# A change to a kernel

A Trainium2 kernel in raw Bass. Each change is traced through the code before it is run; then its result is given, and at the end why.

## The inputs

From the reference program:

~~~python
kernel_name = 'mk_adaln_d2_jaxref_r8_c1f089'
~~~

The reference program's inputs, by name, type and shape:

~~~text
L0_attn_x: float32 [4, 1024, 128]
L0_attn_Wq: float32 [128, 128]
L0_attn_Wk: float32 [128, 128]
L0_attn_Wv: float32 [128, 128]
L0_attn_Wo: float32 [128, 128]
L0_attn_bo: float32 [128]
L0_attn_rel_emb: float32 [32, 16]
L0_ffn_Wg: float32 [8, 128]
L0_ffn_W1: float32 [8, 256, 128]
L0_ffn_b1: float32 [8, 256]
L0_ffn_A1: float32 [8, 16, 128]
L0_ffn_B1: float32 [8, 256, 16]
L0_ffn_W2: float32 [8, 128, 256]
L0_ffn_b2: float32 [8, 128]
L0_ffn_A2: float32 [8, 16, 256]
L0_ffn_B2: float32 [8, 128, 16]
L0_ffn_W3: float32 [8, 256, 128]
L0_ffn_b3: float32 [8, 256]
L0_ffn_A3: float32 [8, 16, 128]
L0_ffn_B3: float32 [8, 256, 16]
L0_c: float32 [4, 128]
L0_wmod: float32 [128, 768]
L1_attn_Wq: float32 [128, 1024]
L1_attn_Wk: float32 [128, 1024]
L1_attn_Wv: float32 [128, 1024]
L1_attn_Wr: float32 [1024, 128]
L1_ffn_wqkv: float32 [2, 128, 1536]
L1_ffn_q_scale: float32 [2, 64]
L1_ffn_k_scale: float32 [2, 64]
L1_ffn_wo: float32 [2, 512, 128]
L1_ffn_ln_g: float32 [2, 128]
L1_ffn_ln_b: float32 [2, 128]
L1_ffn_w1: float32 [2, 128, 682]
L1_ffn_b1: float32 [2, 682]
L1_ffn_w2: float32 [2, 341, 128]
L1_ffn_b2: float32 [2, 128]
L1_c: float32 [4, 128]
L1_wmod: float32 [128, 768]
~~~

## The kernel

This version passes the check below. Parts that the changes do not touch are left out, as marked.

~~~python
import math
from contextlib import ExitStack
import numpy as np
import concourse.bass as bass
from concourse import mybir
F32 = mybir.dt.float32
F32R = mybir.dt.float32r
BF16 = mybir.dt.bfloat16
U32 = mybir.dt.uint32
ALU = mybir.AluOpType
ACT = mybir.ActivationFunctionType
AX = mybir.AxisListType.X
ds = bass.ds
P = 128
BATCH, SEQ, DIM = 4, 1024, 128
TOKENS = BATCH * SEQ
TILES = TOKENS // P
TB = SEQ // P
BANK = 512
HEADS = 16
PAIRS = BATCH * HEADS // 2
# ... lines 22 to 25 left out
LDEPTH, LHEADS, LDH, LWIN = 2, 8, 64, 64
# ... lines 27 to 41 left out
def rotary_tables():
    half = np.arange(0, LDH, 2, dtype=np.float32)
    inv = (1.0 / 10000.0 ** (half / LDH)).astype(np.float32)
    t = np.arange(SEQ, dtype=np.float32)
    f = (t[:, None] * inv[None, :]).astype(np.float32)
    f = np.concatenate([f, f], -1)
    base = ((half + 0.4 * LDH) / (1.4 * LDH)).astype(np.float32)
    power = ((t - SEQ // 2) / float(LWIN // 2)).astype(np.float32)
# ... lines 50 to 53 left out
    return np.stack([c * s, n * s, c / s, n / s]).astype(np.float32)
# ... lines 55 to 60 left out
    def sb(name, shape, dt=F32):
        return ctx.enter_context(nc.sbuf_tensor(name, shape, dt))
# ... lines 63 to 68 left out
def kept(nc, stage_sems, name):
    stage_sems.append(nc.alloc_semaphore(name))
# ... lines 71 to 74 left out
def setup(nc, g):
    stage_sems = []
    with ExitStack() as ctx:
        ctx.callback(give_back, nc, stage_sems)
        def sb(name, shape, dt=F32):
            return ctx.enter_context(nc.sbuf_tensor(name, shape, dt))
        def sem(name):
            return kept(nc, stage_sems, name)
# ... lines 83 to 100 left out
        with nc.Block() as block:
# ... lines 102 to 121 left out
            def _(act):
                act.wait_ge(loaded, 144)
                act.activation(silu_c[:], cT[:], ACT.Silu).then_inc(silu_done, 1)
                for n in range(FLIPS):
                    act.wait_ge(flip_mm, n + 1)
                    act.activation(g.toeplitz_all[:, 2 * n:2 * n + 2, :].rearrange("p h j -> p (h j)"), g.ps[:, 5 + n % 2, :],
                                   ACT.Copy).then_inc(flip_out, 1)
            @block.tensor
            def _(pe):
# ... lines 131 to 134 left out
                for l in range(2):
                    for j in range(6):
                        col = (l * 6 + j) * BATCH
                        mm = pe.matmul(g.ps[:, 0, col:col + BATCH], wmod[:, l, j * DIM:(j + 1) * DIM],
# ... lines 139 to 141 left out
                for l in range(2):
                    for n, j in enumerate((2, 5)):
# ... lines 144 to 182 left out
def norm_modulate(nc, g, layer, which, add_ga_bo=False, shift=False):
    tag = f"n{layer}{which}_"
    stage_sems = []
    with ExitStack() as ctx:
        ctx.callback(give_back, nc, stage_sems)
        def sem(name):
            return kept(nc, stage_sems, tag + name)
# ... lines 190 to 196 left out
        held = sem("held")
        s_cols, c_cols = g.mod_cols[:, layer, 3 * which, :], g.mod_cols[:, layer, 3 * which + 1, :]
        with nc.Block() as block:
            @block.vector
            def _(dve):
                with dve.Fori(0, BATCH) as b:
                    for t in range(TB):
                        last = dve.bn_stats(stats[:, t, :], g.x[:, ds(b * TB + t, 1), :].rearrange("p a d -> p (a d)"))
                    last.then_inc(stats_done, 1)
                    dve.wait_ge(stats_done, b + 1)
                    settle(dve, held)
# ... lines 208 to 216 left out
                    for t in range(TB):
                        last = dve.tensor_scalar(xn[:, t, :], g.x[:, ds(b * TB + t, 1), :].rearrange("p a d -> p (a d)"),
                                                 mv[:, t, 0:1], rstd[:, t:t + 1], ALU.subtract, ALU.mult)
                    last.then_inc(xn_done, 1)
                    if add_ga_bo:
                        dve.wait_ge(xn_done, b + 1)
                        dve.tensor_tensor(g.x[:, ds(b * TB, TB), :], g.x[:, ds(b * TB, TB), :],
                                          g.ga_bo[:, ds(b, 1), :].to_broadcast([P, TB, DIM]), ALU.add)
            @block.scalar
            def _(act):
                with act.Fori(0, BATCH) as b:
# ... lines 228 to 230 left out
                    for half in range(2):
                        for rows in (TOP, LOW) if shift else (slice(0, P),):
                            dst = shifted(g.zA, rows, b, half * BANK, BANK) if shift else \
                                g.hT[:, ds(b * SEQ + half * BANK, BANK)]
                            last = act.activation(dst, g.ps[rows, half, :], ACT.Identity, bias=s_cols[rows, ds(b, 1)],
                                                  scale=c_cols[rows, ds(b, 1)])
# ... lines 237 to 247 left out
def split_project(nc, g):
    stage_sems = []
    with ExitStack() as ctx:
        ctx.callback(give_back, nc, stage_sems)
        def sb(name, shape, dt=F32):
            return ctx.enter_context(nc.sbuf_tensor(name, shape, dt))
        def sem(name):
            return kept(nc, stage_sems, name)
# ... lines 256 to 263 left out
        with nc.Block() as block:
# ... lines 265 to 275 left out
            def _(pe):
                pe.wait_ge(w_in, 16)
                pe.wait_ge(scaled, 1)
                for c in range(CHUNKS):
# ... lines 280 to 287 left out
                    for t in range(4):
                        tok = c * BANK + t * P
                        mm = pe.matmul(g.ps[:, 4 + c % 2, t * P:(t + 1) * P], g.hT[:, tok:tok + P], w[:, 2, :],
# ... lines 291 to 293 left out
            def _(dve):
                dve.wait_ge(w_in, 16)
                dve.tensor_scalar(w[:, 0, :], w[:, 0, :], -float(np.float32(8 ** -0.5)), None, ALU.mult).then_inc(scaled, 1)
                for c in range(CHUNKS):
# ... lines 298 to 303 left out
                    dve.tensor_tensor(rest[:], both, parts[0][:, c % 2], ALU.subtract).then_inc(rest_done, 1)
# ... lines 305 to 307 left out
                    dve.tensor_tensor(parts[2][:, c % 2], rest[:], parts[1][:, c % 2], ALU.subtract).then_inc(part_done, 1)
            @block.scalar
            def _(act):
                for c in range(CHUNKS):
                    act.wait_ge(v_mm, c + 1)
                    act.activation(g.v_all[:, 4 * c:4 * c + 4, :], g.ps[:, 4 + c % 2, :].rearrange("p (t d) -> p t d", t=4),
                                   ACT.Copy).then_inc(v_out, 1)
class Plan:
    JOBS = 2 * PAIRS
    TILES_OF = ((0, 3, 4, 7), (1, 2, 5, 6))
    ORDER = (3, 2, 1, 0)
    def __init__(self, layer):
# ... lines 320 to 326 stand in the diff
            self.index["prep", 0, n] = self.total
            self.total += 1
        for J in range(self.JOBS + 2):
            for s in range(8):
                for kind, job, n in self.items(J, s):
                    self.index[kind, job, n] = self.total
# ... lines 333 to 337 left out
    def width(self, J, i):
        return (self.TILES_OF[J % 2][i] + 1) * P if self.causal else SEQ
# ... lines 340 to 342 left out
    def plains(self, J, u=0):
# ... lines 344 to 354 left out
        return None, None
    def items(self, J, s):
        out = []
        if s == 1 and 0 <= J - 2 < self.JOBS:
# ... lines 359 to 366 stand in the diff
        return f(4 * it + jj)
    per = f(4 * 3 + jj) - f(4 * 2 + jj)
    return it * per + (f(4 * 2 + jj) - 2 * per)
def wait(eng, sem, it, jj, f):
    v = at(it, jj, f)
    if not isinstance(v, int) or v > 0:
        eng.wait_ge(sem, v)
def settle(eng, sem):
    eng.sem_inc(sem, 1)
def turns(eng, plan, turn):
    last = plan.JOBS // 4 - 1
    for jj in range(4):
        turn(0, jj, jj)
    with eng.Fori(1, last) as it:
        for jj in range(4):
            turn(it, jj, 8 + jj)
    for jj in range(6):
# ... lines 384 to 386 left out
def attention(nc, g, layer):
    plan = Plan(layer)
    tag = f"a{layer}_"
# ... lines 390 to 392 left out
    JOBS = plan.JOBS
    stage_sems = []
    with ExitStack() as ctx:
        ctx.callback(give_back, nc, stage_sems)
        def sb(name, shape, dt=F32):
            return ctx.enter_context(nc.sbuf_tensor(tag + name, shape, dt))
        def sem(name):
            return kept(nc, stage_sems, tag + name)
        if layer == 0:
# ... lines 402 to 412 stand in the diff
        w_out_raw = [sb(f"w_out_raw{n}", [P, DIM]) for n in range(2)]
        w_out = [sb(f"w_out{n}", [P, DIM]) for n in range(2)]
        probs = [sb(f"probs{n}", [P, 2, 4, SEQ]) for n in range(2)]
        turned = [[sb(f"turned{h}{n}", [P, BANK]) for n in range(2)] for h in range(2)]
# ... lines 417 to 426 left out
        shared = g.ps[:, 7, :]
# ... lines 428 to 437 left out
        item_done = sem("item_done")
        item_out = sem("item_out")
        w_out_done = sem("w_out_done")
        if layer == 0:
            stack_in = [sem(f"stack_in{n}") for n in range(2)]
            v_done = sem("v_done")
            table_done = sem("table_done")
        else:
            weights_in = sem("weights_in")
# ... lines 447 to 452 stand in the diff
        def unit(u):
            return plan.ORDER[u // 2], u % 2
        with nc.Block() as block:
            @block.sync
            def _(sp):
                if layer == 0:
                    sp.wait_ge(cleared, 1)
                    def pair(it, n):
                        wait(sp, scores_done, it, 2 * n, lambda J: 8 * (J - 2))
                        settle(sp, held["sp"])
                        wait(sp, w_out_done, it, 2 * n, lambda J: J // 2 - 1)
                        settle(sp, held["sp"])
                        tok = (it // 4) * SEQ
                        head = (it % 4) * 4 + 2 * n
                        for slot in range(SLOTS):
                            for a, part, dst in ((0, slot // 3, q_stack[n][0]), (1, slot % 3, k_stack[n])):
                                src = g.qk_dram[part, a, ds(head * 8, 16), ds(tok, SEQ)]
                                sp.dma_start(dst[8 * slot:8 * slot + 8], src.rearrange("(h d) t -> d h t", d=8))\
                                    .then_inc(stack_in[n], 16)
                        for h in range(2):
                            sp.dma_start(w_out_raw[n][32 * h:32 * h + 8, :],
                                         g.w0_out[ds((head + h) * 8, 8), :]).then_inc(stack_in[n], 16)
                    for n in range(2):
                        pair(0, n)
                    with sp.Fori(1, PAIRS // 2) as it:
                        for n in range(2):
                            pair(it, n)
# ... lines 480 to 495 stand in the diff
                    pair(0, 1)
                    with sp.Fori(1, PAIRS // 2) as it:
                        for n in range(2):
                            pair(it, n)
            @block.gpsimd
            def _(pool):
                if layer == 0:
                    zeroed = [q_stack[0][0], q_stack[1][0], k_stack[0], k_stack[1]]
# ... lines 504 to 511 left out
                else:
                    pool.memset(causal_rows[:], 50.0).then_inc(cleared, 1)
                    pool.wait_ge(cleared, 1)
                    pool.affine_select(out=causal_rows[:], in_=causal_rows[:], compare_op=ALU.is_gt, fill=0.0,
                                       base=0, pattern=[[1, SEQ]], channel_multiplier=-1).then_inc(cleared, 1)
                def pair(it, n):
                    b = it // 4
                    if layer == 0:
                        head = (it % 4) * 4 + 2 * n
                        wait(pool, product_done, it, 2 * n, lambda J: plan.step(J - 2))
                        pool.tensor_copy(v[n][:, :, :, 0:8], g.v_all[:, ds(b * TB, TB), ds(head * 8, 16)].rearrange(
                            "p t (h d) -> p t h d", h=2)).then_inc(v_done, 1)
                        wait(pool, min_done, it, 2 * n, lambda J: 8 * (J - 2))
                        pool.tensor_copy(toeplitz[n][:], g.toeplitz_all[:, ds(head, 2), :]).then_inc(table_done, 1)
# ... lines 526 to 537 stand in the diff
                    pool.tensor_tensor(w_out[n][:], raw[:],
                                       g.gate_rows[:, layer, 0, ds(b, 1), :].rearrange("p a d -> p (a d)"),
                                       ALU.mult).then_inc(w_out_done, 1)
                for n in range(2):
                    pair(0, n)
                with pool.Fori(1, PAIRS // 2) as it:
                    for n in range(2):
                        pair(it, n)
            @block.tensor
            def _(pe):
# ... lines 548 to 562 stand in the diff
                    index = lambda J2: plan.index[key[0], J2 + key[1] - J, key[2]]
                    if key[0] == "prep":
                        index = lambda J2: plan.index["prep", J2 // 2 + 1, key[2]]
                    wait(pe, item_out, it, jj, index)
                    if key[0] == "prep":
                        mm = prep(it, jj, J, key)
                    elif key[0] == "r":
                        wait(pe, wide_done, it, jj, lambda J2: J2)
                        for i in range(4):
                            mm = pe.transpose(shared[:, i * P:(i + 1) * P], inv_wide[:, i].rearrange("p h r -> p (h r)"),
                                              g.ident[:])
                    else:
                        lag = J - key[1]
                        wait(pe, out_done, it, jj, lambda J2: J2 - lag + 1)
                        wait(pe, w_out_done, it, jj, lambda J2: (J2 - lag) // 2 + 1)
                        for i in range(4):
                            mm = pe.matmul(shared[:, i * P:(i + 1) * P], out_T[:, i * P:(i + 1) * P],
                                           w_out[key[1] // 2 % 2][:], start=True, stop=True)
                    mm.then_inc(item_done, 1)
                def turn(it, jj, J):
                    n = J // 2 % 2
                    for s in range(8):
                        i, h = unit(s)
                        if J < JOBS:
# ... lines 587 to 593 stand in the diff
                            for k0 in range(0, width, BANK):
                                k1 = min(width, k0 + BANK)
                                for m, q in enumerate(q_stack[n]):
                                    mm = pe.matmul(scores_bank(s)[:, k0:k1], q[:, h, q0:q0 + P], k_stack[n][:, h, k0:k1],
                                                   start=(m == 0), stop=(m == len(q_stack[n]) - 1))
                            mm.then_inc(scores_done, 1)
                        if 0 <= J - 1 < JOBS and s < plan.steps(J - 1):
                            if s == 0:
                                wait(pe, probs_done, it, jj, lambda J2: 8 * J2)
                            for h in range(2):
                                wait(pe, turned_out[h], it, jj, lambda J2: plan.step(J2 - 1) + s)
# ... lines 605 to 608 left out
                        for key in plan.items(J, s):
                            item(it, jj, J, key)
                        job, kt = plan.product(J, s)
                        if job is not None and 0 <= job < JOBS:
                            lag = J - job
                            if kt == 0:
                                wait(pe, out_done, it, jj, lambda J2: J2 - lag)
                                wait(pe, v_done, it, jj, lambda J2: ((J2 - lag) // 2 + 1) * (1 if layer == 0 else 2))
                            off = plan.first(job, kt)
                            for h in range(2):
                                wait(pe, turned_out[h], it, jj, lambda J2: plan.step(J2 - lag) + kt + 1)
# ... lines 620 to 623 left out
                for n in range(plan.prep):
                    if n:
                        pe.wait_ge(item_out, n)
                    prep(0, 0, None, ("prep", 0, n)).then_inc(item_done, 1)
                turns(pe, plan, turn)
            @block.vector
# ... lines 630 to 654 stand in the diff
                        i, h = unit(s)
                        if J < JOBS:
                            n = J // 2 % 2
                            wait(dve, scores_done, it, jj, lambda J2: 8 * J2 + s + 1)
                            width, plain = plan.width(J, i), plan.plain(J, i)
# ... lines 660 to 662 left out
                            if plain:
                                dve.tensor_reduce(plain_min[:, slot:slot + 1], sc[:, 0:plain], AX, ALU.min)\
                                   .then_inc(plain_done, 1)
                                wait(dve, plain_done, it, jj, lambda J2: plan.plains(J2, s + 1))
                                floor = plain_min[:, slot:slot + 1]
                            rest = width - plain
                            if layer == 0:
                                if s == 0:
                                    wait(dve, table_done, it, jj, lambda J2: J2 // 2 + 1)
# ... lines 672 to 676 left out
                            settle(dve, held["dve"])
# ... lines 678 to 680 left out
                        if 0 <= J - 1 < JOBS and s < plan.steps(J - 1):
                            wait(dve, turn_done[0], it, jj, lambda J2: plan.step(J2 - 1) + s + 1)
                            wait(dve, product_done, it, jj, lambda J2: plan.step(J2 - 1) + s - 1)
                            off = plan.first(J - 1, s)
                            dve.tensor_copy(turned[0][s % 2][:, off:], turn_bank[0][:, off:]).then_inc(turned_out[0], 1)
                        if s == 1 and 0 <= J - 1 < JOBS:
                            wait(dve, probs_done, it, jj, lambda J2: 8 * J2)
                            dve.reciprocal(inv_sum[:], row_sum[:, (J - 1) % 2]).then_inc(inv_done, 1)
                            wait(dve, inv_done, it, jj, lambda J2: J2)
                            if not (isinstance(it, int) and J - 2 < 0):
                                wait(dve, item_done, it, jj, lambda J2: plan.index["r", J2 - 2, 0] + 1)
                            dve.tensor_copy(inv_wide[:].rearrange("p i h r -> p i (h r)")[:, :, 0:2 * rows].rearrange(
                                "p i (h r) -> p i h r", h=2),
# ... lines 694 to 701 stand in the diff
                                wait(dve, item_done, it, jj, lambda J2: plan.index["y", J2 - lag, 0] + 1)
                                row = (it * 4 + (jj - lag)) // 16
                                fours = g.x[:, ds(row * TB, TB), :].rearrange("p (a t) d -> p a t d", a=2)
                                mine = fours[:, :, 0:4:3, :] if key[1] % 2 == 0 else fours[:, :, 1:3, :]
                                dve.tensor_tensor(mine, mine, shared.rearrange("p (a t d) -> p a t d", a=2, t=2), ALU.add)\
                                   .then_inc(item_out, 1)
                        job, kt = plan.product(J, s)
                        if job is not None and 0 <= job < JOBS and kt == plan.steps(job) - 1:
                            lag = J - job
                            wait(dve, product_done, it, jj, lambda J2: plan.step(J2 - lag) + kt + 1)
                            wait(dve, item_out, it, jj, lambda J2: plan.index["r", J2 - lag, 0] + 1)
                            if job > 0:
                                wait(dve, item_done, it, jj, lambda J2: plan.index["y", J2 - lag - 1, 0] + 1)
                            dve.tensor_tensor(out_T[0:2 * rows, :], out_bank[0:2 * rows, :], inv_rows[0:2 * rows, :],
                                              ALU.mult).then_inc(out_done, 1)
# ... lines 717 to 737 stand in the diff
                        i, h = unit(s)
                        if 0 <= J - 1 < JOBS and s < plan.steps(J - 1):
                            wait(act, turn_done[1], it, jj, lambda J2: plan.step(J2 - 1) + s + 1)
                            wait(act, product_done, it, jj, lambda J2: plan.step(J2 - 1) + s - 1)
                            off = plan.first(J - 1, s)
                            act.activation(turned[1][s % 2][:, off:], turn_bank[1][:, off:], ACT.Copy)\
                               .then_inc(turned_out[1], 1)
                        if J < JOBS:
                            wait(act, min_done, it, jj, lambda J2: 8 * J2 + s + 1)
                            if s == 0:
                                wait(act, turn_done[1], it, jj, lambda J2: plan.step(J2 - 1))
                                wait(act, inv_done, it, jj, lambda J2: J2 - 1)
                            slot = 8 * (J % 2) + s
                            width = plan.width(J, i)
                            act.activation(probs[J % 2][:, h, i, 0:width], scores_bank(s)[:, 0:width], ACT.Exp,
# ... lines 753 to 768 stand in the diff
    CHUNKS = TOKENS // BANK
    stage_sems = []
    with ExitStack() as ctx:
        ctx.callback(give_back, nc, stage_sems)
        def sb(name, shape, dt=F32):
            return ctx.enter_context(nc.sbuf_tensor("e_" + name, shape, dt))
        def sem(name):
            return kept(nc, stage_sems, "e_" + name)
# ... lines 777 to 791 left out
        index = sb("index", [P, TILES, 2])
# ... lines 793 to 807 left out
        with nc.Block() as block:
            @block.sync
            def _(sp):
                loads = ((lora_a, g.lora_a), (lora_b, g.lora_b), (w1, g.w1), (w3, g.w3), (lora_a2, g.lora_a2),
                         (lora_b2, g.lora_b2), (w2, g.w2), (w_gate, g.w_gate), (iota, g.iota), (b13, g.b13), (b2, g.b2))
                for dst, src in loads:
                    sp.dma_start(dst[:], src).then_inc(loaded, 16)
            @block.tensor
            def _(pe):
# ... lines 817 to 827 left out
                for n, (kind, a, e) in enumerate(merges):
                    if n >= 4:
                        pe.wait_ge(merged, n - 3)
                    for j in range(2):
# ... lines 832 to 834 left out
                        else:
                            for m in range(2):
                                col = (2 * j + m) * DIM
                                mm = pe.matmul(g.ps[:, n % 4, col:col + DIM], lora_a2[:, e + j, m * P:(m + 1) * P],
# ... lines 839 to 848 left out
            def _(act):
                for c in range(CHUNKS):
                    act.wait_ge(logit_mm, c + 1)
                    act.activation(logits_T[:, c * BANK:(c + 1) * BANK], g.ps[0:EXPERTS, 6 + c % 2, :], ACT.Copy)\
# ... lines 853 to 855 left out
                for c in range(CHUNKS):
                    act.wait_ge(gate_turned, c + 1)
                    act.activation(gates_T[:, c * BANK:(c + 1) * BANK], g.ps[0:EXPERTS, 4 + c % 2, :], ACT.Copy)\
                       .then_inc(gate_out, 1)
            @block.vector
            def _(dve):
# ... lines 862 to 868 left out
                dve.tensor_tensor(gap[:], best[:, :, 1], best[:, :, 0], ALU.subtract).then_inc(route, 1)
# ... lines 870 to 876 left out
                dve.tensor_copy(index[:], best_at[:, :, 0:2]).then_inc(route, 1)
# ... lines 878 to 880 left out
                for n, dst in ((0, gates), (1, second)):
                    last = dve.tensor_tensor(dst[:], iota[:].unsqueeze(1).to_broadcast(wide),
                                             index[:, :, n:n + 1].to_broadcast(wide), ALU.is_equal)
                last.then_inc(exp_done, 1)
                dve.wait_ge(exp_done, 2)
                for n, dst in ((0, gates), (1, second)):
                    last = dve.tensor_tensor(dst[:], dst[:], weight[:, :, n:n + 1].to_broadcast(wide), ALU.mult)
# ... lines 888 to 890 left out
                for n, (kind, a, e) in enumerate(merges):
# ... lines 892 to 898 left out
        with nc.Block() as block:
            @block.gpsimd
            def _(pool):
                with pool.Fori(0, CHUNKS) as c:
                    pool.wait_ge(bias_mm, c + 1)
                    pool.tensor_copy(gates_chunk[:], gates_T[:, ds(c * BANK, BANK)]).then_inc(bias_in, 1)
            @block.tensor
            def _(pe):
# ... lines 907 to 916 left out
                with pe.Fori(0, CHUNKS) as c:
                    for e in range(EXPERTS):
                        for m in range(2):
                            i = 2 * e + m
                            pe.wait_ge(hidden_done, c * EM + i + 1)
                            for n, w in enumerate((w1, w3)):
                                mm = pe.matmul(g.ps[:, 2 * n + i % 2, :], w[:, e, m * P:(m + 1) * P],
                                               g.hT[:, ds(c * BANK, BANK)], start=True, stop=True)
# ... lines 925 to 936 left out
            def _(act):
                act.sem_inc(bias_out, 1)
                with act.Fori(0, CHUNKS) as c:
                    for i in range(EM):
# ... lines 941 to 943 left out
                        if i == 1:
                            act.wait_ge(bias_mm, c + 2)
                            act.wait_ge(gated_done, c + 1)
                            act.activation(acc[:].rearrange("p t d -> p (t d)"), g.ps[:, 6, :], ACT.Copy).then_inc(bias_out, 1)
            @block.vector
            def _(dve):
# ... lines 950 to 952 left out
                def accumulate(c, e):
# ... lines 954 to 958 left out
                    for t in range(4):
                        last = dve.scalar_tensor_tensor(
                            acc[:, t, :], g.ps[:, 4 + e % 2, t * DIM:(t + 1) * DIM],
                            gates[:, ds(c * 4 + t, 1), e:e + 1].rearrange("p a e -> p (a e)"), acc[:, t, :], ALU.mult, ALU.add)
                    last.then_inc(acc_done, 1)
                with dve.Fori(0, CHUNKS) as c:
# ... lines 965 to 975 left out
                    dve.tensor_tensor(gated[:], acc[:], g.gate_rows[:, 0, 1, ds(c // 2, 1), :].to_broadcast([P, 4, DIM]),
                                      ALU.mult).then_inc(gated_done, 1)
                    dve.wait_ge(gated_done, c + 2)
                    rowsx = g.x[:, ds(c * 4, 4), :]
                    dve.tensor_tensor(rowsx, rowsx, gated[:], ALU.add).then_inc(x_done, 1)
def shifted(z, rows, b, t0, n):
    lo = t0 + (1 if rows.start else 0)
    return z[rows, ds(b, 1), ds(lo, n)].rearrange("p a t -> p (a t)")
TOP, LOW = slice(0, 64), slice(64, 128)
def local_attention(nc, g, layer):
    stage_sems = []
    with ExitStack() as ctx:
        ctx.callback(give_back, nc, stage_sems)
        def sb(name, shape, dt=F32):
            return ctx.enter_context(nc.sbuf_tensor(f"t{layer}_{name}", shape, dt))
        def sem(name):
            return kept(nc, stage_sems, f"t{layer}_{name}")
        G = 4
        KEYS = P + LWIN
# ... lines 995 to 1018 left out
        square_done, v_done = sem("square_done"), sem("v_done")
# ... lines 1020 to 1038 left out
        loaded, ready, tables, held = sem("loaded"), sem("ready"), sem("tables"), sem("held")
# ... lines 1040 to 1042 left out
        def reach(eng, sem, count):
            if not isinstance(count, int) or count > 0:
                eng.wait_ge(sem, count)
# ... lines 1046 to 1053 left out
        with nc.Block() as block:
            @block.sync
            def _(sp):
                for dst, src in ((w[:], g.wqkv[layer]), (wo[:], g.wo[layer]), (rot[:], g.rotary), (mask[:], g.band)):
                    sp.dma_start(dst, src).then_inc(loaded, 16)
                for n, src in enumerate((g.q_scale, g.k_scale)):
                    sp.dma_start(scale_rows[:, n, :], src[layer].partition_broadcast(P)).then_inc(loaded, 16)
            @block.gpsimd
            def _(pool):
                def take(b, t):
                    pool.tensor_copy(h_tile[t % 2][:], g.zA[:, ds(b, 1), ds(t * P, P)].rearrange("p a t -> p (a t)"))\
                        .then_inc(h_done, 1)
                def add_products(n):
                    reach(pool, rotate_done, n + 1)
                    settle(pool, held)
                    reach(pool, front_done, n)
                    settle(pool, held)
                    pool.tensor_tensor(rotated[:], by_cos[:], by_sin[:], ALU.add).then_inc(pool_step, 1)
                def over_norm(n):
                    reach(pool, floor_done, n + 1)
                    settle(pool, held)
                    reach(pool, rotated_done, n)
                    settle(pool, held)
                    pool.tensor_tensor(inv_norm[:], squared_norm[:], minus_half[:], ALU.pow).then_inc(inv_done, 1)
                    reach(pool, pool_step, n + 1)
                    settle(pool, held)
                    reach(pool, inv_done, n + 1)
                    settle(pool, held)
                    pool.tensor_tensor(rotated[:], rotated[:], inv_norm[:].unsqueeze(2).to_broadcast([P, 16, LDH]),
                                       ALU.mult).then_inc(rotated_done, 1)
                def scale(k, s):
                    reach(pool, inv_sum_done, k + 1)
                    settle(pool, held)
# ... lines 1087 to 1113 left out
            def _(pe):
                def qkv(n, t):
# ... lines 1116 to 1118 left out
                    for a in range(3):
                        if a == 2:
                            reach(pe, v_done, n)
# ... lines 1122 to 1131 left out
                def turn_probs(k, s, fronts=None):
# ... lines 1133 to 1139 left out
                    for j in range(G):
                        for own in range(2):
                            col = j % 2 * 2 * P + own * P
                            mm = pe.transpose(g.ps[:, 5 + j // 2, col:col + P], probs[s][:, j, own * P:(own + 1) * P], g.ident[:])
                    mm.then_inc(turn_done, 1)
                def product(k, t, s):
# ... lines 1146 to 1148 left out
                    for pair in range(2):
                        for own in range(2):
                            for odd in range(2):
                                h = s * G + 2 * pair + odd
                                col = odd * 2 * P + own * P
# ... lines 1154 to 1208 left out
            def _(act):
# ... lines 1210 to 1214 left out
                def take_v(n, t):
                    reach(act, qkv_done, n + 1)
                    act.activation(v_ring[:, t % TB + 1, :], g.ps[:, 2, :], ACT.Copy).then_inc(v_done, 1)
                def exps(k, s):
# ... lines 1219 to 1221 left out
                    for j in range(G):
                        done = act.activation(probs[s][:, j, P - LWIN:], g.ps[:, 3 + j // 2, j % 2 * KEYS:(j % 2 + 1) * KEYS],
                                              ACT.Exp, bias=row_min[:, s, j:j + 1], scale=-1.0,
                                              accum_out=row_sum[:, s, j:j + 1])
                    done.then_inc(probs_done, 1)
                def evacuate(k, s):
                    reach(act, turn_done, k + 1)
                    reach(act, product_done, k - 1)
                    act.activation(probs_T[s][:, 1, :], g.ps[:, 6, :], ACT.Copy).then_inc(turned6, 1)
# ... lines 1231 to 1353 left out
def mlp(nc, g, layer):
    stage_sems = []
    with ExitStack() as ctx:
        ctx.callback(give_back, nc, stage_sems)
        def sb(name, shape, dt=F32):
            return ctx.enter_context(nc.sbuf_tensor(f"m{layer}_{name}", shape, dt))
        def sem(name):
            return kept(nc, stage_sems, f"m{layer}_{name}")
# ... lines 1362 to 1367 left out
        cols = sb("cols", [P, 3])
# ... lines 1369 to 1380 left out
        up_done, gelu_done, hidden_done, down_done, z_done, held = map(sem, (
# ... lines 1382 to 1387 left out
        with nc.Block() as block:
            @block.sync
            def _(sp):
                for dst, src in ((w1[:], g.mw1[layer]), (w2[:], g.mw2[layer]), (b1[:], g.mb1[layer]), (cols[:], g.mcols[layer])):
                    sp.dma_start(dst, src).then_inc(loaded, 16)
# ... lines 1393 to 1482 left out
            def _(dve):
# ... lines 1484 to 1496 left out
                def centre(n, c, u):
# ... lines 1498 to 1500 left out
                    dve.tensor_tensor(centred[u][:], z_shifted(g.zB, c), g.ps[:, 0, :], ALU.subtract).then_inc(centred_done, 1)
# ... lines 1502 to 1516 left out
                def add(c, u):
                    dve.wait_ge(down_done, c * 3 + 6)
                    for rows in (TOP, LOW):
                        t0 = (c % 2) * BANK
# ... lines 1521 to 1543 left out
def finish(nc, g):
    stage_sems = []
    with ExitStack() as ctx:
        ctx.callback(give_back, nc, stage_sems)
        def sem(name):
            return kept(nc, stage_sems, "f_" + name)
# ... lines 1550 to 1552 left out
        with nc.Block() as block:
            @block.tensor
            def _(pe):
                for c in range(CHUNKS):
                    if c >= 4:
                        pe.wait_ge(scaled, c - 3)
                    for t in range(4):
                        b, t0 = c // 2, (c % 2) * BANK + t * P
# ... lines 1561 to 1581 left out
def program(nc, g, stages=("l0a", "l0f", "l1a", "l1f")):
    with ExitStack() as ctx:
        allocate(nc, ctx, g)
        g.qk_dram = nc.dram_tensor("qk_dram", [3, 2, P, TOKENS], BF16, kind="Internal").ap()
# ... lines 1586 to 1603 left out
        if "l1f" in stages:
            g.zA = ctx.enter_context(nc.sbuf_tensor("zA", [P, BATCH, SEQ + 1], F32))
# ... lines 1606 to 1686 left out
~~~

## The check

Each version is built for the chip and then run in the instruction-level simulator with its race detector on. The run must end, and the outputs must be finite and agree with the reference within bounds. A version can fail by a data race, a semaphore race, a deadlock, NaN or inf, wrong values, a read of memory that it has not written, or a refusal by the build. The simulator fills memory that was never written with NaN and refuses most reads of bytes that still belong to an earlier tile.

## Change 1, to the kernel above

~~~diff
--- before.py
+++ after.py
@@ -320,7 +320,7 @@
         self.layer = layer
         self.causal = layer == 0
         self.rows = 32 if layer == 0 else 64
-        self.prep = 0 if layer == 0 else 10
+        self.prep = 0 if layer == 0 else 6
         self.total = 0
         self.index = {}
         for n in range(self.prep):
@@ -359,8 +359,8 @@
             out.append(("y", J - 2, 0))
         if s == 2 and 0 <= J - 1 < self.JOBS:
             out.append(("r", J - 1, 0))
-        if self.prep and s >= 3 and J < self.JOBS - 2:
-            out.append(("prep", J // 2 + 1, 5 * (J % 2) + s - 3))
+        if self.prep and s in (3, 5, 7) and J < self.JOBS - 2:
+            out.append(("prep", J // 2 + 1, 3 * (J % 2) + (s - 3) // 2))
         return out
 def at(it, jj, f):
     if isinstance(it, int):
@@ -402,11 +402,11 @@
             q_stack = [[sb(f"q_stack{n}", [P, 2, SEQ], BF16)] for n in range(2)]
             toeplitz = [sb(f"toeplitz{n}", [P, 2, 2 * P]) for n in range(2)]
         else:
-            q_stack = [[sb(f"q_hi{n}", [P, 2, SEQ], F32R), sb(f"q_lo{n}", [P, 2, SEQ], F32R)] for n in range(2)]
+            q_stack = [[sb(f"q_stack{n}", [P, 2, SEQ], F32R), sb(f"q_turned{n}", [P, 2, SEQ], F32R)] for n in range(2)]
             causal_rows = sb("causal_rows", [P, SEQ])
             h_pair = sb("h_pair", [P, SEQ])
-            w_qk = sb("w_qk", [P, 2, 2, 2, 64])
-            w_q = sb("w_q", [P, 2, 2, 64])
+            w_qk = sb("w_qk", [P, 2, 2 * 64])
+            w_q = sb("w_q", [P, 2 * 64])
             w_v = sb("w_v", [P, 2 * 64])
         k_stack = [sb(f"k_stack{n}", [P, 2, SEQ], F32R if layer else BF16) for n in range(2)]
         v = [sb(f"v{n}", [P, TB, 2, rows]) for n in range(2)]
@@ -447,6 +447,7 @@
             w_q_done = sem("w_q_done")
             hi_done = sem("hi_done")
             lo_done = sem("lo_done")
+            turned_q = sem("turned_q")
             v_done = sem("v_done")
         cleared = sem("cleared")
         held = {e: sem("held_" + e) for e in ("dve", "pool", "sp")}
@@ -480,16 +481,14 @@
                 else:
                     def pair(it, n):
                         if not (isinstance(it, int) and 2 * it + n == 0):
-                            wait(sp, item_done, it, 2 * n, lambda J: plan.index["prep", J // 2 - 1, 9] + 1)
+                            wait(sp, item_done, it, 2 * n, lambda J: plan.index["prep", J // 2 - 1, 5] + 1)
                             settle(sp, held["sp"])
                             wait(sp, w_out_done, it, 2 * n, lambda J: J // 2)
                         settle(sp, held["sp"])
                         col = (it % 4) * 256 + 128 * n
                         sp.dma_start(h_pair[:], g.hT[:, ds((it // 4) * SEQ, SEQ)]).then_inc(weights_in, 16)
                         for a in range(2):
-                            for copy in range(2):
-                                sp.dma_start(w_qk[:, a, :, copy, :], g.w1_qk[a, :, ds(col, 128)].rearrange(
-                                    "p (h d) -> p h d", h=2)).then_inc(weights_in, 16)
+                            sp.dma_start(w_qk[:, a, :], g.w1_qk[a, :, ds(col, 128)]).then_inc(weights_in, 16)
                         sp.dma_start(w_v[:], g.w1_v[:, ds(col, 128)]).then_inc(weights_in, 16)
                         sp.dma_start(w_out_raw[0][:], g.w1_out[ds(col, 128), :]).then_inc(weights_in, 16)
                     pair(0, 0)
@@ -526,12 +525,20 @@
                         pool.wait_ge(stack_in[n], it * LOADS + LOADS)
                         raw = w_out_raw[n]
                     else:
-                        pool.wait_ge(weights_in, (it * 2 + n) * 112 + 112)
+                        pool.wait_ge(weights_in, (it * 2 + n) * 80 + 80)
                         if not (isinstance(it, int) and 2 * it + n == 0):
-                            wait(pool, item_done, it, 2 * n, lambda J: plan.index["prep", J // 2 - 1, 3] + 1)
+                            wait(pool, item_done, it, 2 * n, lambda J: plan.index["prep", J // 2 - 1, 1] + 1)
                         settle(pool, held["pool"])
                         pool.tensor_scalar(w_q[:], w_qk[:, 0], -0.125, None, ALU.mult).then_inc(w_q_done, 1)
                         raw = w_out_raw[0]
+                        for half in range(2):
+                            wait(pool, lo_done, it, 2 * n, lambda J: 4 * (J // 2) + half + 1)
+                            settle(pool, held["pool"])
+                            cols = slice(half * BANK, (half + 1) * BANK)
+                            for m, (dst, src) in enumerate(((slice(0, 64), slice(64, 128)), (slice(64, 128), slice(0, 64)))):
+                                pool.tensor_copy(q_stack[n][1][dst, :, cols], q_stack[n][0][src, :, cols]).then_inc(turned_q, 1)
+                                wait(pool, turned_q, it, 2 * n, lambda J: 4 * (J // 2) + 2 * half + m + 1)
+                                settle(pool, held["pool"])
                     if not (isinstance(it, int) and it == 0):
                         wait(pool, item_done, it, 2 * n, lambda J: plan.index["y", J - 3, 0] + 1)
                     settle(pool, held["pool"])
@@ -548,15 +555,14 @@
                 def prep(it, jj, J, key):
                     _, p, n = key
                     if n == 0:
-                        wait(pe, weights_in, it, jj, lambda J: 112 * (J // 2 + 2)) if J is not None else pe.wait_ge(weights_in, 112)
+                        wait(pe, weights_in, it, jj, lambda J: 80 * (J // 2 + 2)) if J is not None else pe.wait_ge(weights_in, 80)
                         wait(pe, w_q_done, it, jj, lambda J: J // 2 + 2) if J is not None else pe.wait_ge(w_q_done, 1)
-                    if n < 8:
-                        a, h, half = n // 4, n // 2 % 2, n % 2
-                        w = w_q[:, h] if a == 0 else w_qk[:, 1, h]
-                        return pe.matmul(shared, w.rearrange("p c d -> p (c d)"), h_pair[:, half * BANK:(half + 1) * BANK],
+                    if n < 4:
+                        half = n % 2
+                        return pe.matmul(shared, w_q[:] if n < 2 else w_qk[:, 1, :], h_pair[:, half * BANK:(half + 1) * BANK],
                                          start=True, stop=True)
                     for t in range(4):
-                        tok = (4 * (n - 8) + t) * P
+                        tok = (4 * (n - 4) + t) * P
                         mm = pe.matmul(shared[:, t * P:(t + 1) * P], h_pair[:, tok:tok + P], w_v[:], start=True, stop=True)
                     return mm
                 def item(it, jj, J, key):
@@ -587,7 +593,8 @@
                             if s == 0 and layer == 0:
                                 pe.wait_ge(stack_in[n], it * LOADS + LOADS)
                             if s == 0 and layer == 1:
-                                wait(pe, lo_done, it, jj, lambda J2: 8 * (J2 // 2 + 1))
+                                wait(pe, lo_done, it, jj, lambda J2: 4 * (J2 // 2 + 1))
+                                wait(pe, turned_q, it, jj, lambda J2: 4 * (J2 // 2 + 1))
                             wait(pe, probs_done, it, jj, lambda J2: 8 * J2 + s - 1)
                             q0 = plan.TILES_OF[J % 2][i] * P
                             width = plan.width(J, i)
@@ -630,25 +637,20 @@
             def _(dve):
                 def split(it, jj, J, key):
                     _, p, n = key
-                    a, h, half = n // 4, n // 2 % 2, n % 2
-                    cols = slice(half * BANK, (half + 1) * BANK)
-                    hi = (q_stack[p % 2][0] if a == 0 else k_stack[p % 2])[:, h, cols]
-                    dve.tensor_copy(hi, shared).then_inc(hi_done, 1)
-                    count = lambda J2: 8 * (J2 // 2 + 1) + n + 1
+                    cols = slice((n % 2) * BANK, (n % 2 + 1) * BANK)
+                    stack = q_stack[p % 2][0] if n < 2 else k_stack[p % 2]
                     if J is None:
                         dve.wait_ge(hi_done, n + 1)
                     else:
-                        wait(dve, hi_done, it, jj, count)
-                    if a == 0:
-                        done = dve.tensor_tensor(q_stack[p % 2][1][:, h, cols], shared, hi.bitcast(F32), ALU.subtract)
-                    else:
-                        low = hi[64:128].bitcast(F32)
-                        done = dve.tensor_tensor(k_stack[p % 2][64:128, h, cols], shared[64:128], low, ALU.subtract)
+                        wait(dve, hi_done, it, jj, lambda J2: 4 * (J2 // 2 + 1) + n + 1)
+                    for h, (own, other) in enumerate(((slice(0, 64), slice(64, 128)), (slice(64, 128), slice(0, 64)))):
+                        done = dve.tensor_tensor(stack[other, h, cols], shared[own], stack[own, h, cols].bitcast(F32),
+                                                 ALU.subtract)
                     done.then_inc(lo_done, 1)
                     if J is None:
                         dve.wait_ge(lo_done, n + 1)
                     else:
-                        wait(dve, lo_done, it, jj, count)
+                        wait(dve, lo_done, it, jj, lambda J2: 4 * (J2 // 2 + 1) + n + 1)
                     dve.sem_inc(item_out, 1)
                 def turn(it, jj, J):
                     for s in range(8):
@@ -694,8 +696,7 @@
                                 inv_sum[:].rearrange("p (i h) -> p i h", h=2).unsqueeze(3).to_broadcast([P, 4, 2, rows]))\
                                .then_inc(wide_done, 1)
                         for key in plan.items(J, s):
-                            if key[0] == "prep" and key[2] < 8:
-                                wait(dve, item_done, it, jj, lambda J2: plan.index["prep", J2 // 2 + 1, key[2]] + 1)
+                            if key[0] == "prep" and key[2] < 4:
                                 split(it, jj, J, key)
                             if key[0] == "y":
                                 lag = J - key[1]
@@ -717,21 +718,27 @@
                 if layer == 0:
                     dve.memset(inv_wide[:], 0.0)
                     dve.memset(out_T[:], 0.0)
-                for n in range(min(8, plan.prep)):
-                    dve.wait_ge(item_done, n + 1)
+                for n in range(min(4, plan.prep)):
                     split(0, 0, None, ("prep", 0, n))
                 turns(dve, plan, turn)
             @block.scalar
             def _(act):
+                def round_up(key):
+                    _, p, n = key
+                    cols = slice((n % 2) * BANK, (n % 2 + 1) * BANK)
+                    stack = q_stack[p % 2][0] if n < 2 else k_stack[p % 2]
+                    for h, own in enumerate((slice(0, 64), slice(64, 128))):
+                        done = act.activation(stack[own, h, cols], shared[own], ACT.Copy)
+                    done.then_inc(hi_done, 1)
                 def copy_v(it, jj, J, key):
                     _, p, n = key
-                    t0 = 4 * (n - 8)
+                    t0 = 4 * (n - 4)
                     act.activation(v[p % 2][:, t0:t0 + 4].rearrange("p t h d -> p t (h d)"),
                                    shared.rearrange("p (t c) -> p t c", t=4), ACT.Copy).then_inc(v_done, 1)
                     if J is None:
-                        act.wait_ge(v_done, n - 7)
+                        act.wait_ge(v_done, n - 3)
                     else:
-                        wait(act, v_done, it, jj, lambda J2: 2 * (J2 // 2 + 1) + n - 7)
+                        wait(act, v_done, it, jj, lambda J2: 2 * (J2 // 2 + 1) + n - 3)
                     act.sem_inc(item_out, 1)
                 def turn(it, jj, J):
                     for s in range(8):
@@ -753,16 +760,22 @@
                                            bias=row_min[:, slot:slot + 1], scale=-1.0,
                                            accum_out=row_sum[:, J % 2, 2 * i + h:2 * i + h + 1]).then_inc(probs_done, 1)
                         for key in plan.items(J, s):
-                            if key[0] == "prep" and key[2] >= 8:
+                            if key[0] == "prep":
                                 wait(act, item_done, it, jj, lambda J2: plan.index["prep", J2 // 2 + 1, key[2]] + 1)
-                                copy_v(it, jj, J, key)
+                                if key[2] < 4:
+                                    round_up(key)
+                                else:
+                                    copy_v(it, jj, J, key)
                             if key[0] == "r":
                                 wait(act, item_done, it, jj, lambda J2: plan.index["r", J2 - 1, 0] + 1)
                                 wait(act, out_done, it, jj, lambda J2: J2 - 1)
                                 act.activation(inv_rows[:], shared, ACT.Copy).then_inc(item_out, 1)
-                for n in range(8, plan.prep):
+                for n in range(plan.prep):
                     act.wait_ge(item_done, n + 1)
-                    copy_v(0, 0, None, ("prep", 0, n))
+                    if n < 4:
+                        round_up(("prep", 0, n))
+                    else:
+                        copy_v(0, 0, None, ("prep", 0, n))
                 turns(act, plan, turn)
 def experts(nc, g):
     EM = EXPERTS * 2
~~~

### Trace

1. The hunks, in order; all act on layer 1.
- `self.prep` goes from 10 to 6.
- `items`: prep items sit at s = 3, 5, 7, with index `3 * (J % 2) + (s - 3) // 2`.
- Buffers: `q_stack{n}` and `q_turned{n}` are F32R [P, 2, SEQ]; `w_qk` is [P, 2, 128]; `w_q` is [P, 128].
- New semaphore `turned_q`.
- SP waits for prep item 5 and issues 5 DMAs per pair instead of 7.
- Pool: `weights_in` in steps of 80, `item_done` on prep 1, four new copies into `q_turned` behind `lo_done` and `turned_q`.
- PE `prep`: 80 per pair; n 0-1 make q, 2-3 make k, 4-5 make v, all into `shared` (PSUM bank 7).
- PE scores wait for `lo_done` and `turned_q` at 4 per pair.
- DVE `split`: the copy goes; two `tensor_tensor` write the opposite partition half.
- DVE turn and prologue: threshold 4; the `item_done` waits are dropped.
- ACT: new `round_up` increments `hi_done`; `copy_v` offsets shift by 4; ACT now serves all six prep items.

2. Item numbers. JOBS = 64. Even J gives n = 0, 1, 2 and odd J gives n = 3, 4, 5, both for pair `J // 2 + 1`. `J < 62` ends at pair 31. Each pair gets six items. The prologue holds indices 0 to 5. J = 0 gives prep(1, 0..2) = 6, 7, 8. J = 1 gives r(0) = 9 and prep(1, 3..5) = 10, 11, 12. From J = 2 on, every job holds 5 items, so `at` sees 20 per four jobs and its extrapolation is exact inside the loop.

3. `weights_in`. `h_pair`, two `w_qk`, `w_v` and `w_out_raw[0]` make 5 × 16 = 80. Pool waits for 80, 160, up to 2560 for pair 31. PE at J = 0 waits for `80 * 2 = 160`, pair 1. Can a later pair's DMAs fill the count early? SP issues pair p only after `item_done` passes prep(p-1, 5) and `w_out_done >= p`, which follow PE's and pool's waits on the earlier total. SP for p = 1 waits for index 5 + 1 = 6, for p = 2 for 13. In the loop, `at` evaluates J = 8 and 12, both in the linear range; it = 1, n = 0 gives J = 4, prep(1, 5) + 1. True value 13. prep(p, 5) lies in job 2p - 1: job 3 ends at 22, job 5 at 32, so prep(3, 5) = 32, prep(5, 5) = 52, and f(8) = 33, f(12) = 53, per = 20, giving 20 + 33 - 40 = 13. The two agree.

4. `hi_done` and `lo_done`. `round_up` increments once per item with n < 4, four per pair. `split` waits for `4 * (J2 // 2 + 1) + n + 1`: J = 0, n = 0 gives 5; J = 1, n = 3 gives 8; J = 61, n = 3 gives 128 = 4 × 32. Does dropping DVE's `item_done` wait free it to read `shared` before the matmul ends? ACT waits on `item_done` before `round_up`, and DVE waits on `hi_done`, so the chain PE, ACT, DVE holds. ACT's reads of bank 7 end before DVE's begin, and PE's next write waits on `item_out`, raised after `lo_done`.

5. Pool copies. For pair p, half 0 waits for `lo_done >= 4p + 1`, the q split of columns 0:512; half 1 waits for 4p + 2. `turned_q` counts 4p + 1 to 4p + 4, and PE waits for `4 * (J2 // 2 + 1)`. Is there a cycle? `w_q_done` for pair p is raised before these waits, PE's prep(p, 0) at job 2p - 2 waits for only that one of Pool's semaphores, and `turned_q` is first needed at job 2p. The later wait on y(2p - 3), issued at job 2p - 1, stands after the copies. No cycle forms. Is `q_turned[n]` overwritten while pair p - 2 still reads it? Its last scores are at job 2p - 3, before the prep matmul of job 2p - 2 in PE order, and the Trainium skill, "PSUM — Partial Sum Buffer", states that matmuls complete in program order. `lo_done` follows that matmul's `item_done`.

6. Coverage. For head 0, ACT writes the high part at partitions 0:64 and DVE the low part at 64:128; for head 1 the halves are swapped. All of `q_stack[n][0]` and `k_stack[n]` are written before use. `q_turned` swaps the halves for both heads. Head 0 scores: [qh; ql]·[kh; kl] + [ql; qh]·[kh; kl] gives all four products, as before.

7. Partitions of `split`. For h = 0 the inputs are `shared[0:64]` in PSUM and `stack[0:64]` in SBUF, with output at 64:128. Both inputs start at the same partition, and only one comes from PSUM. The Trainium skill, "VectorE: DVE Perf Modes", says the back end compares the start partitions of the SBUF inputs and refuses a mismatch; here there is one SBUF input. The two instructions write different h slices and read none of each other's bytes. On an output moved by 64 partitions the Trainium skill does not say.

8. The pool copy moves 64:128 to 0:64 and back in SBUF, which the engine can reach. The Trainium skill, "GPSIMD Engine Reference", ties core k to partitions 16k to 16k + 15 for ordinary compute and warns that consecutive Pool instructions do not order the cores; the `turned_q` wait after each copy supplies that order. It does not state whether a copy may start input and output at different partitions. Both operands are raw F32R, while `split` reads the same tensor only through `.bitcast(F32)`. ACT writing F32R is also new: the old writer was DVE. No printed rule refuses either, and none grants it; this stays open as a build risk.

9. Same-engine neighbours and `settle`. `round_up` increments only on its second activation; the first precedes it in ACT's FIFO queue, the pattern `done.then_inc` also taken by `split`. `settle` raises `held["pool"]` between consecutive waits; no printed line waits on `held`. The pool's read of `w_out_raw[0]` still precedes `w_out_done`, which SP awaits. `w_q` is rewritten after prep(p-1, 1), its last reader.

10. `copy_v`: n = 4, 5 wait for `v_done` 1, 2 in the prologue and 3, 4 at J = 1. PE expects two per pair. SBUF shrinks.

11. Weighing. Counts, coverage and the arithmetic close. No certain fault is found. The riskiest new access is the pool's cross-partition F32R read of `q_stack[n][0]`, ordered by `wait(pool, lo_done, ...)` and handed on by `wait(pe, turned_q, ...)`. The open risk is a refusal of that copy or of the F32R operands at build. The forecast is a pass, with refusal the likeliest failure.

Verdict before the run: it passes the check (chance of passing: 60 in 100).

### Result

The version passed the check.

## Why change 1 passed

A near version failed with a data race:

~~~text
RaceCondition: Serialization hazard (Pool instruction with Q7 core 0 reading SBUF partitions 64-79 then Pool instruction with Q7 core 4 reading SBUF partitions 64-79): the earlier instruction is Pool instruction #125 and engine Pool is only synchronized with Pool instructions through #122 when the current instruction issues; two Q7 cores both reading, or both writing, the same 16 SBUF partitions at the same time can corrupt data and hang the Pool engine (seen on trn2 hardware). Make the Pool engine wait for the earlier instruction's completion before it issues the current one.
Earlier instruction:
[cut]
~~~

From that version to this one:

~~~diff
--- before.py
+++ after.py
@@ -536,7 +536,8 @@
                             settle(pool, held["pool"])
                             cols = slice(half * BANK, (half + 1) * BANK)
-                            for dst, src in ((slice(0, 64), slice(64, 128)), (slice(64, 128), slice(0, 64))):
-                                done = pool.tensor_copy(q_stack[n][1][dst, :, cols], q_stack[n][0][src, :, cols])
-                            done.then_inc(turned_q, 1)
+                            for m, (dst, src) in enumerate(((slice(0, 64), slice(64, 128)), (slice(64, 128), slice(0, 64)))):
+                                pool.tensor_copy(q_stack[n][1][dst, :, cols], q_stack[n][0][src, :, cols]).then_inc(turned_q, 1)
+                                wait(pool, turned_q, it, 2 * n, lambda J: 4 * (J // 2) + 2 * half + m + 1)
+                                settle(pool, held["pool"])
                     if not (isinstance(it, int) and it == 0):
                         wait(pool, item_done, it, 2 * n, lambda J: plan.index["y", J - 3, 0] + 1)
@@ -594,5 +595,5 @@
                             if s == 0 and layer == 1:
                                 wait(pe, lo_done, it, jj, lambda J2: 4 * (J2 // 2 + 1))
-                                wait(pe, turned_q, it, jj, lambda J2: 2 * (J2 // 2 + 1))
+                                wait(pe, turned_q, it, jj, lambda J2: 4 * (J2 // 2 + 1))
                             wait(pe, probs_done, it, jj, lambda J2: 8 * J2 + s - 1)
                             q0 = plan.TILES_OF[J % 2][i] * P
~~~

The weak place is the Pool block that fills `q_stack[n][1]`. Its first copy writes `slice(0, 64)` from `slice(64, 128)`. Q7 cores are counted from the operand's start partition, so core 0 reads partitions 64-79, as the message says of the earlier instruction.

In the near version `done.then_inc(turned_q, 1)` came once per half, and the only Pool wait on `turned_q` was missing. A later Pool instruction could therefore issue with that copy unfinished. The message gives the rule: two Q7 cores reading, or writing, the same 16 partitions at once can corrupt data and hang Pool on trn2. Different tensors do not help.

The later instruction reads 64-79 with core 4, so its operand starts at partition 0 and spans more than 64 partitions. The reverse copy reads only 0:64 and does not fit. The message is cut; the likely partner is `pool.tensor_tensor(w_out[n][:], raw[:], ...)`, after the copy of half 1.

The passing version increments after every copy and waits with `wait(pool, turned_q, it, 2 * n, lambda J: 4 * (J // 2) + 2 * half + m + 1)`. Pair p waits for 4p+1 to 4p+4, so each copy ends before the next Pool instruction issues. PE's wait `4 * (J2 // 2 + 1)` equals that count, 128 for pair 31. This version on a chip: not run.

The trace in hindsight. Step 8 named the deciding `turned_q` wait, but for the skill page's stale-read warning, not the message's hazard of two cores on the same 16 partitions. Its map 16k to 16k+15 holds only for start 0. Step 11's closing lines, `lo_done` and PE's `turned_q` wait, did not close the near version's race.

Step 3's counts stand: prep(3, 5) = 32 and prep(5, 5) = 52 give f(8) = 33, f(12) = 53 and 13 at it = 1. Step 2's "extrapolation is exact inside the loop" is false for one wait. Pool's `item_done` wait for pair 2 (it = 1, n = 0) has f(8) = 27 and f(12) = 47, which give 20 + 27 - 40 = 7, while prep(1, 1) + 1 is 8. The rewrite of `w_q` is still ordered, because Pool first waits on `weights_in` for pair 2, whose DMAs SP issues only after `item_done` reaches 13. Step 2's five items per job also end at job 61.

The build doubts of steps 7 and 8 (shifted output, F32R on Pool and ACT) are settled for the build and simulator.

To carry over. Where a change adds a Pool copy whose operand starts at a partition other than 0, work out which Q7 core touches each 16 partitions in it and in the Pool instructions around it. Check for a wait on its completion before the next Pool instruction, even where the tensors differ.
